# A change to a kernel

A Trainium2 kernel in Tile for eight cores. Each change is traced through the code before it is run; then its result is given, and at the end why.

## The inputs

From the reference program:

~~~python
kernel_name = 'mk_decoder_preln_d1_seqx_r2_ff607e'
~~~

The reference program's inputs, by name, type and shape, before any split over the cores:

~~~text
x: bfloat16 [16, 256, 512]
ctx_1024: bfloat16 [16, 256, 512]
L0_attn_W_in: bfloat16 [2048, 512]
L0_attn_conv_w: bfloat16 [1024, 4]
L0_attn_conv_b: bfloat16 [1024]
L0_attn_W_xproj: bfloat16 [33, 1024]
L0_attn_A_log: bfloat16 [16]
L0_attn_D_param: bfloat16 [1024]
L0_attn_W_out: bfloat16 [512, 1024]
L0_xattn_Wq: bfloat16 [512, 512]
L0_xattn_bq: bfloat16 [512]
L0_xattn_Wk: bfloat16 [512, 512]
L0_xattn_bk: bfloat16 [512]
L0_xattn_Wv: bfloat16 [512, 512]
L0_xattn_bv: bfloat16 [512]
L0_xattn_Wo: bfloat16 [512, 512]
L0_xattn_bo: bfloat16 [512]
L0_ffn_Wr: bfloat16 [512, 8]
L0_ffn_br: bfloat16 [8]
L0_ffn_W1: bfloat16 [8, 512, 2048]
L0_ffn_b1: bfloat16 [8, 2048]
L0_ffn_W2: bfloat16 [8, 2048, 512]
L0_ffn_b2: bfloat16 [8, 512]
~~~

## The kernel

This version passes the check below.

~~~python
import concourse.bass as bass
import concourse.tile as tile
from concourse import mybir
from concourse.libnrt import PhysicalAddress, get_dma_mask_from_physical, logical_to_physical_core_id
from concourse.masks import make_identity
ALL = ("core_a", "core_b", "hbm")
F32 = mybir.dt.float32
BF = mybir.dt.bfloat16
I32 = mybir.dt.int32
U32 = mybir.dt.uint32
OP = mybir.AluOpType
AF = mybir.ActivationFunctionType
X = mybir.AxisListType.X
GROUPS = [list(range(8))]
CAP = 615
def input_shard_spec():
    s = {"x": (ALL, None, None), "ctx_1024": (ALL, None, None)}
    s["L0_ffn_W1"] = (ALL, None, None)
    s["L0_ffn_W2"] = (ALL, None, None)
    s["L0_ffn_b1"] = (ALL, None)
    s["L0_ffn_b2"] = (ALL, None)
    return s
def kernel(tc, ins, outs):
    nc = tc.nc
    V, S, G, T = nc.vector, nc.scalar, nc.gpsimd, nc.tensor
    out = outs[0]
    cnt = [0]
    def evac(o, i):
        cnt[0] += 1
        if cnt[0] % 2:
            V.tensor_copy(out=o, in_=i)
        else:
            S.copy(out=o, in_=i)
    def bc(ap, axis, n):
        a = ap.unsqueeze(axis)
        sh = list(a.shape)
        sh[axis] = n
        return a.broadcast_to(sh)
    main = tc.sbuf_pool(name="main", bufs=1)
    dram = tc.tile_pool(name="dram", bufs=1, space=bass.MemoryType.DRAM)
    with main as mp, dram as dp:
        midp = tc.sbuf_pool(name="mid", bufs=1)
        mid = midp.__enter__()
        ident = mp.tile([128, 128], BF, name="ident")
        make_identity(nc, ident[:])
        ones = mp.tile([1, 512], BF, name="ones")
        G.memset(ones[:], 1.0)
        ones128 = mp.tile([128, 128], BF, name="ones128")
        G.memset(ones128[:], 1.0)
        zer = mid.tile([128, 2048], BF, name="zer")
        G.memset(zer[:], 0.0)
        ustrict = mp.tile([128, 128], BF, name="ustrict")
        G.affine_select(out=ustrict[:], in_=ones128[:], pattern=[[1, 128]], compare_op=OP.is_gt, fill=0.0,
                        base=0, channel_multiplier=-1)
        bmask = mid.tile([128, 8, 32], F32, name="bmask")
        G.memset(bmask[:], 1.0)
        G.affine_select(out=bmask[:], in_=bmask[:], pattern=[[-16, 8], [0, 32]], compare_op=OP.is_ge, fill=0.0,
                        base=0, channel_multiplier=1)
        G.affine_select(out=bmask[:], in_=bmask[:], pattern=[[16, 8], [0, 32]], compare_op=OP.is_ge, fill=0.0,
                        base=15, channel_multiplier=-1)
        sel = mid.tile([128, 8, 32], F32, name="sel")
        G.memset(sel[:], 0.0)
        G.tensor_copy(out=sel[:, :, 15:16], in_=bmask[:, :, 0:1])
        cmask = mid.tile([128, 2, 256], F32, name="cmask")
        G.memset(cmask[:], 1.0)
        G.affine_select(out=cmask[:], in_=cmask[:], pattern=[[-128, 2], [1, 256]], compare_op=OP.is_ge, fill=0.0,
                        base=0, channel_multiplier=-1)
        iota8 = mp.tile([128, 8], F32, name="iota8")
        G.iota(iota8[:], pattern=[[1, 8]], base=0, channel_multiplier=0, allow_small_or_imprecise_dtypes=True)
        iotab = mp.tile([128, 128], BF, name="iotab")
        G.iota(iotab[:], pattern=[[1, 128]], base=1, channel_multiplier=0, allow_small_or_imprecise_dtypes=True)
        iota16 = mp.tile([128, 16], F32, name="iota16")
        G.iota(iota16[:], pattern=[[1, 16]], base=1, channel_multiplier=0, allow_small_or_imprecise_dtypes=True)
        thr6 = mp.tile([128, 6], F32, name="thr6")
        G.iota(thr6[:], pattern=[[128, 6]], base=1, channel_multiplier=0, allow_small_or_imprecise_dtypes=True)
        G.memset(thr6[:, 5:6], float(CAP + 1))
        vals = mp.tile([128, 32, 6], F32, name="vals")
        G.iota(vals[:, :, 0], pattern=[[0, 32]], base=0, channel_multiplier=1, allow_small_or_imprecise_dtypes=True)
        G.iota(vals[:, :, 1].rearrange("p (r j) -> p r j", j=4), pattern=[[1, 8], [0, 4]], base=0,
               channel_multiplier=0, allow_small_or_imprecise_dtypes=True)
        G.iota(vals[:, :, 2].rearrange("p (r j) -> p r j", j=4), pattern=[[0, 8], [1, 4]], base=0,
               channel_multiplier=0, allow_small_or_imprecise_dtypes=True)
        G.memset(vals[:, :, 3], 1.0)
        xs = mid.tile([128, 4, 512], BF, name="xs")
        nc.sync.dma_start(out=xs[:], in_=ins["x"][:, :, :].rearrange("b t d -> (b t) d").rearrange("(p j) d -> p j d", j=4))
        b1 = mp.tile([128, 16], BF, name="b1")
        b2 = mp.tile([1, 512], BF, name="b2")
        bqk = mid.tile([128, 2, 4], BF, name="bqk")
        bvo = mid.tile([1, 2, 512], BF, name="bvo")
        Wr = mp.tile([128, 4, 8], BF, name="Wr")
        br = mp.tile([1, 8], BF, name="br")
        WoutT = mid.tile([128, 8, 512], BF, name="WoutT")
        WqT = mid.tile([128, 4, 512], BF, name="WqT")
        WkT = mid.tile([128, 4, 512], BF, name="WkT")
        WvT = mid.tile([128, 4, 512], BF, name="WvT")
        WoT = mid.tile([128, 4, 512], BF, name="WoT")
        x1 = mid.tile([128, 4, 512], F32, name="x1")
        kT = mid.tile([128, 4, 512], BF, name="kT")
        vaug = mid.tile([128, 4, 16, 33], BF, name="vaug")
        ydr = [dp.tile([4096, 256], BF, name=f"ydr{h}") for h in range(2)]
        xall = dp.tile([4096, 512], BF, name="xall")
        def ln(dst, src_tiles, pool):
            mv = pool.tile([128, 4, 2], F32, name="mv")
            for j in range(4):
                st = pool.tile([128, 6], F32, name="st")
                V.bn_stats(out=st[:], in_=src_tiles(j))
                V.bn_aggr(out=mv[:, j, :], in_=st[:])
            rs = pool.tile([128, 4], F32, name="rs")
            lv = pool.tile([128, 4], F32, name="lv")
            V.tensor_scalar(out=lv[:], in0=mv[:, :, 1], scalar1=1e-5, scalar2=None, op0=OP.add)
            S.activation(out=rs[:], in_=lv[:], func=AF.Ln)
            S.activation(out=rs[:], in_=rs[:], func=AF.Exp, scale=-0.5)
            for j in range(4):
                V.tensor_scalar(out=dst[:, j, :], in0=src_tiles(j), scalar1=mv[:, j, 0:1], scalar2=rs[:, j:j + 1],
                                op0=OP.subtract, op1=OP.mult)
        def act_T(dstT, src, ps, natural):
            for j0 in (0, 2):
                tp = ps.tile([128, 2, 4, 128], BF, name="tp")
                for jj in range(2):
                    for k in range(4):
                        T.transpose(out=tp[:, jj, k, :], in_=src[:, j0 + jj, k * 128:(k + 1) * 128], identity=ident[:])
                if natural:
                    for jj in range(2):
                        evac(dstT[:, :, (j0 + jj) * 128:(j0 + jj + 1) * 128], tp[:, jj])
                else:
                    for jj in range(2):
                        evac(dstT[:].rearrange("d k (p j) -> d k p j", j=4)[:, :, :, j0 + jj], tp[:, jj])
        def w_T(dst, raw, ntiles, nk, ps):
            kk = 8 // ntiles
            for k in range(0, nk, kk):
                tp = ps.tile([128, kk, ntiles, 128], BF, name="tp")
                for q in range(kk):
                    for o in range(ntiles):
                        T.transpose(out=tp[:, q, o, :], in_=raw[:, o, (k + q) * 128:(k + q + 1) * 128], identity=ident[:])
                evac(dst[:, k:k + kk, :], tp[:].rearrange("p k o q -> p k (o q)"))
        with tc.sbuf_pool(name="pa", bufs=1) as pa, tc.sbuf_pool(name="raw", bufs=6) as raw, tc.psum_pool(name="psA", bufs=1) as psA0, \
                tc.psum_pool(name="psT", bufs=2) as psT, tc.psum_pool(name="psM", bufs=4) as psM:
            Winr = []
            for h in range(4):
                Winr.append(raw.tile([128, 4, 512], BF, name="raw"))
                nc.sync.dma_start(out=Winr[h][:],
                                  in_=ins["L0_attn_W_in"][512 * h:512 * h + 512, :].rearrange("(o p) d -> p o d", p=128))
            cw = pa.tile([128, 8, 4], BF, name="cw")
            S.dma_start(out=cw[:], in_=ins["L0_attn_conv_w"][:, :].rearrange("(c p) k -> p c k", p=128))
            cbb = pa.tile([128, 8], BF, name="cbb")
            Db = pa.tile([128, 8], BF, name="Db")
            with nc.allow_non_contiguous_dma(reason="small"):
                S.dma_start(out=cbb[:], in_=ins["L0_attn_conv_b"][:].rearrange("(c p) -> p c", p=128))
                S.dma_start(out=Db[:], in_=ins["L0_attn_D_param"][:].rearrange("(c p) -> p c", p=128))
            alb = pa.tile([128, 1], BF, name="alb")
            with nc.allow_non_contiguous_dma(reason="small"):
                for i in range(8):
                    S.dma_start(out=alb[16 * i:16 * i + 16, :], in_=ins["L0_attn_A_log"][:].rearrange("(s o) -> s o", o=1))
            Wxr = pa.tile([33, 1024], BF, name="Wxr")
            S.dma_start(out=Wxr[:], in_=ins["L0_attn_W_xproj"][:, :])
            ctr = pa.tile([128, 4, 512], BF, name="ctr")
            nc.sync.dma_start(out=ctr[:], in_=ins["ctx_1024"][:, :, :].rearrange("b t d -> (b t) d").rearrange("(i p) d -> p i d", p=128))
            Woutr = []
            for h in range(2):
                Woutr.append(raw.tile([128, 2, 1024], BF, name="raw"))
                nc.sync.dma_start(out=Woutr[h][:], in_=ins["L0_attn_W_out"][256 * h:256 * h + 256, :].rearrange("(o p) d -> p o d", p=128))
            Wqr = []
            for i, n in enumerate(("Wk", "Wv", "Wq", "Wo")):
                Wqr.append(raw.tile([128, 4, 512], BF, name="raw"))
                nc.sync.dma_start(out=Wqr[i][:], in_=ins["L0_xattn_" + n][:, :].rearrange("(o p) d -> p o d", p=128))
            with nc.allow_non_contiguous_dma(reason="small"):
                S.dma_start(out=b1[:], in_=ins["L0_ffn_b1"][0].rearrange("(c p) -> p c", p=128))
                S.dma_start(out=bqk[:, 0, :], in_=ins["L0_xattn_bq"][:].rearrange("(c p) -> p c", p=128))
                S.dma_start(out=bqk[:, 1, :], in_=ins["L0_xattn_bk"][:].rearrange("(c p) -> p c", p=128))
                S.dma_start(out=Wr[:], in_=ins["L0_ffn_Wr"][:, :].rearrange("(k p) e -> p k e", p=128))
            S.dma_start(out=b2[:], in_=ins["L0_ffn_b2"][:, :])
            S.dma_start(out=bvo[:, 0, :], in_=ins["L0_xattn_bv"][:].rearrange("(o d) -> o d", o=1))
            S.dma_start(out=bvo[:, 1, :], in_=ins["L0_xattn_bo"][:].rearrange("(o d) -> o d", o=1))
            S.dma_start(out=br[:], in_=ins["L0_ffn_br"][:].rearrange("(o d) -> o d", o=1))
            for h in range(8):
                nc.sync.dma_start(out=ydr[h % 2][h // 2 * 1024:(h // 2 + 1) * 1024, :].rearrange("(p j) d -> p (j d)", j=8), in_=zer[:])
            xn = pa.tile([128, 4, 512], BF, name="xn")
            ln(xn, lambda j: xs[:, j, :], pa)
            xnT = pa.tile([128, 4, 512], BF, name="xnT")
            act_T(xnT, xn, psT, natural=False)
            WinT = pa.tile([128, 4, 2048], BF, name="WinT")
            for h in range(4):
                w_T(WinT[:, :, 512 * h:512 * h + 512], Winr[h], 4, 4, psT)
            diag = pa.tile([128, 8, 4, 128], BF, name="diag")
            cwf = pa.tile([128, 8, 4], F32, name="cwf")
            G.tensor_copy(out=cwf[:], in_=cw[:])
            for c in range(8):
                for k in range(4):
                    G.tensor_scalar(out=diag[:, c, k, :], in0=ident[:], scalar1=cwf[:, c, k:k + 1], scalar2=None, op0=OP.mult)
            cb = pa.tile([128, 8], F32, name="cb")
            V.tensor_copy(out=cb[:], in_=cbb[:])
            Dp = pa.tile([128, 8], F32, name="Dp")
            V.tensor_copy(out=Dp[:], in_=Db[:])
            Ac = pa.tile([128, 1], F32, name="Ac")
            S.activation(out=Ac[:], in_=alb[:], func=AF.Exp)
            V.tensor_scalar(out=Ac[:], in0=Ac[:], scalar1=-1.0, scalar2=None, op0=OP.mult)
            xp = pa.tile([128, 8, 2, 260], BF, name="xp")
            V.memset(xp[:, :, :, 0:4], 0.0)
            sz = pa.tile([128, 8, 512], BF, name="sz")
            xc = pa.tile([128, 8, 512], BF, name="xc")
            for c in range(8):
                ps = psM.tile([128, 512], F32, name="mm")
                for k in range(4):
                    T.matmul(ps[:], lhsT=WinT[:, k, c * 128:(c + 1) * 128], rhs=xnT[:, k, :], start=k == 0, stop=k == 3)
                V.tensor_copy(out=xp[:, c, :, 4:260], in_=ps[:].rearrange("p (b t) -> p b t", b=2))
                ps2 = psM.tile([128, 512], F32, name="mm")
                for k in range(4):
                    T.matmul(ps2[:].rearrange("p (b t) -> p b t", b=2), lhsT=diag[:, c, k, :], rhs=xp[:, c, :, 1 + k:257 + k],
                             start=k == 0, stop=k == 3)
                S.activation(out=xc[:, c, :], in_=ps2[:], func=AF.Silu, bias=cb[:, c:c + 1])
            for c in range(8):
                ps = psM.tile([128, 512], F32, name="mm")
                for k in range(4):
                    T.matmul(ps[:], lhsT=WinT[:, k, 1024 + c * 128:1024 + (c + 1) * 128], rhs=xnT[:, k, :], start=k == 0, stop=k == 3)
                S.activation(out=sz[:, c, :], in_=ps[:], func=AF.Silu)
            tpx = psT.tile([128, 8, 64], BF, name="tp")
            for c in range(8):
                T.transpose(out=tpx[:, c, 0:33], in_=Wxr[:, c * 128:(c + 1) * 128], identity=ident[0:33, 0:33])
            Wx = pa.tile([128, 8, 3, 128], BF, name="Wx")
            for w in range(2):
                V.tensor_copy(out=Wx[:, :, w, :].rearrange("p c (i s) -> p c i s", i=8), in_=bc(tpx[:, :, 16 * w:16 * w + 16], 2, 8))
            V.tensor_copy(out=Wx[:, :, 2, :], in_=tpx[:, :, 32:33].broadcast_to([128, 8, 128]))
            psd = []
            for w in (2, 0, 1):
                ps = psM.tile([128, 512], F32, name="mm")
                for c in range(8):
                    T.matmul(ps[:], lhsT=Wx[:, c, w, :], rhs=xc[:, c, :], start=c == 0, stop=c == 7)
                psd.append(ps)
            pdt, pB, pC = psd
            dt = pa.tile([128, 512], F32, name="dt")
            V.tensor_scalar(out=dt[:], in0=pdt[:], scalar1=20.0, scalar2=None, op0=OP.min)
            S.activation(out=dt[:], in_=dt[:], func=AF.Exp)
            S.activation(out=dt[:], in_=dt[:], func=AF.Ln, bias=1.0)
            V.tensor_scalar(out=dt[:], in0=dt[:], scalar1=0.001, scalar2=0.1, op0=OP.max, op1=OP.min)
            la = pa.tile([128, 512], F32, name="la")
            V.tensor_scalar(out=la[:], in0=dt[:], scalar1=Ac[:, 0:1], scalar2=-20.0, op0=OP.mult, op1=OP.max)
            zf = pa.tile([128, 256], F32, name="zf")
            G.memset(zf[:], 0.0)
            cum = pa.tile([128, 512], F32, name="cum")
            an = pa.tile([128, 2], F32, name="an")
            tmp = pa.tile([128, 256], F32, name="tmp")
            eL = pa.tile([128, 512], F32, name="eL")
            eR = pa.tile([128, 512], F32, name="eR")
            for b in range(2):
                bs = slice(b * 256, b * 256 + 256)
                V.tensor_tensor_scan(out=cum[:, bs], data0=la[:, bs], data1=zf[:], initial=0.0, op0=OP.add, op1=OP.add)
                V.tensor_tensor(out=tmp[:], in0=cum[:, bs], in1=sel[:].rearrange("p i u -> p (i u)"), op=OP.mult)
                V.tensor_reduce(out=an[:, b:b + 1], in_=tmp[:], axis=X, op=OP.add)
                V.tensor_scalar(out=eL[:, bs], in0=cum[:, bs], scalar1=an[:, b:b + 1], scalar2=40.0, op0=OP.subtract, op1=OP.min)
                V.tensor_scalar(out=eR[:, bs], in0=cum[:, bs], scalar1=an[:, b:b + 1], scalar2=-40.0, op0=OP.subtract, op1=OP.max)
            S.activation(out=eL[:], in_=eL[:], func=AF.Exp)
            S.activation(out=eR[:], in_=eR[:], func=AF.Exp, scale=-1.0)
            Bb = pa.tile([128, 512], F32, name="Bb")
            V.tensor_tensor(out=Bb[:], in0=pB[:], in1=dt[:], op=OP.mult)
            V.tensor_scalar(out=Bb[:], in0=Bb[:], scalar1=-10.0, scalar2=10.0, op0=OP.max, op1=OP.min)
            Rm = pa.tile([128, 512], BF, name="Rm")
            V.tensor_tensor(out=Rm[:], in0=Bb[:], in1=eR[:], op=OP.mult)
            Lm = pa.tile([128, 512], BF, name="Lm")
            for b in range(2):
                bs = slice(b * 256, b * 256 + 256)
                G.tensor_tensor(out=eL[:, bs], in0=eL[:, bs], in1=bmask[:].rearrange("p i u -> p (i u)"), op=OP.mult)
            V.tensor_tensor(out=Lm[:], in0=pC[:], in1=eL[:], op=OP.mult)
            MT = pa.tile([128, 2, 2, 256], BF, name="MT")
            for b in range(2):
                for kt in range(2):
                    ps = psM.tile([128, 512], F32, name="mm")
                    T.matmul(ps[:, 0:256], lhsT=Rm[:, b * 256 + kt * 128:b * 256 + kt * 128 + 128], rhs=Lm[:, b * 256:b * 256 + 256],
                             start=True, stop=True)
                    V.tensor_tensor(out=MT[:, b, kt, :], in0=ps[:, 0:256], in1=cmask[:, kt, :], op=OP.mult)
            xct = pa.tile([128, 4, 1024], BF, name="xct")
            for i in range(4):
                tp = psT.tile([128, 8, 128], BF, name="tp")
                for c in range(8):
                    T.transpose(out=tp[:, c, :], in_=xc[:, c, i * 128:(i + 1) * 128], identity=ident[:])
                evac(xct[:, i, :], tp[:].rearrange("p c q -> p (c q)"))
            for h in range(2):
                w_T(WoutT[:, :, 256 * h:256 * h + 256], Woutr[h], 2, 8, psT)
            y2 = sz
            for c in range(8):
                ps = psM.tile([128, 512], F32, name="mm")
                for b in range(2):
                    T.matmul(ps[:, b * 256:b * 256 + 256], lhsT=xct[:, 2 * b, c * 128:(c + 1) * 128], rhs=MT[:, b, 0, :], start=True, stop=False)
                    T.matmul(ps[:, b * 256 + 128:b * 256 + 256], lhsT=xct[:, 2 * b + 1, c * 128:(c + 1) * 128], rhs=MT[:, b, 1, 128:256], start=False, stop=True)
                V.tensor_tensor(out=sz[:, c, :], in0=ps[:], in1=sz[:, c, :], op=OP.mult)
                V.scalar_tensor_tensor(out=y2[:, c, :], in0=xc[:, c, :], scalar=Dp[:, c:c + 1], in1=sz[:, c, :], op0=OP.mult, op1=OP.add)
            for j in range(4):
                ps = psM.tile([128, 512], F32, name="mm")
                for c in range(8):
                    T.matmul(ps[:], lhsT=y2[:, c, :].rearrange("p (t j) -> p t j", j=4)[:, :, j], rhs=WoutT[:, c, :], start=c == 0, stop=c == 7)
                V.tensor_tensor(out=x1[:, j, :], in0=ps[:], in1=xs[:, j, :], op=OP.add)
            for dst, i in ((WkT, 0), (WvT, 1), (WqT, 2), (WoT, 3)):
                w_T(dst, Wqr[i], 4, 4, psT)
            ctT = pa.tile([128, 4, 512], BF, name="ctT", tag="xn")
            act_T(ctT, ctr, psT, natural=True)
            bkf = pa.tile([128, 4], F32, name="bkf")
            V.tensor_copy(out=bkf[:], in_=bqk[:, 1, :])
            for m in range(4):
                ps = psM.tile([128, 512], F32, name="mm")
                for k in range(4):
                    T.matmul(ps[:], lhsT=WkT[:, k, m * 128:(m + 1) * 128], rhs=ctT[:, k, :], start=k == 0, stop=k == 3)
                S.activation(out=kT[:, m, :], in_=ps[:], func=AF.Identity, bias=bkf[:, m:m + 1])
            G.memset(vaug[:, :, :, 32:33], 1.0)
            for i in range(4):
                ps = psM.tile([128, 512], F32, name="mm")
                for k in range(4):
                    T.matmul(ps[:], lhsT=ctT[:, k, i * 128:(i + 1) * 128], rhs=WvT[:, k, :], start=k == 0, stop=False)
                T.matmul(ps[:], lhsT=ones[:, 0:128], rhs=bvo[:, 0, :], start=False, stop=True)
                V.tensor_copy(out=vaug[:, i, :, 0:32], in_=ps[:].rearrange("p (h d) -> p h d", d=32))
        with tc.sbuf_pool(name="late", bufs=1, side="right") as lp:
            W1 = lp.tile([128, 4, 2048], BF, name="W1")
            W2 = lp.tile([128, 16, 512], BF, name="W2")
            x2 = lp.tile([128, 4, 512], F32, name="x2")
            nc.sync.dma_start(out=W1[:], in_=ins["L0_ffn_W1"][0].rearrange("(k p) h -> p k h", p=128))
            nc.sync.dma_start(out=W2[:], in_=ins["L0_ffn_W2"][0].rearrange("(k p) h -> p k h", p=128))
            with tc.sbuf_pool(name="pb", bufs=1) as pb, tc.sbuf_pool(name="pe", bufs=4) as pe:
                x1n = pb.tile([128, 4, 512], BF, name="x1n")
                ln(x1n, lambda j: x1[:, j, :], pb)
                x1nT = pb.tile([128, 4, 512], BF, name="x1nT")
                qT = pb.tile([128, 4, 512], BF, name="qT")
                bqf = pb.tile([128, 4], F32, name="bqf")
                isq = 1.0 / (32.0 ** 0.5)
                V.tensor_scalar(out=bqf[:], in0=bqk[:, 0, :], scalar1=isq, scalar2=None, op0=OP.mult)
                cc = pb.tile([128, 4, 512], BF, name="cc")
                ccT = pb.tile([128, 4, 512], BF, name="ccT")
                with tc.psum_pool(name="psT2", bufs=2) as psT, tc.psum_pool(name="psM2", bufs=2) as psM:
                    act_T(x1nT, x1n, psT, natural=False)
                    for m in range(4):
                        ps = psM.tile([128, 512], F32, name="mm")
                        for k in range(4):
                            T.matmul(ps[:], lhsT=WqT[:, k, m * 128:(m + 1) * 128], rhs=x1nT[:, k, :], start=k == 0, stop=k == 3)
                        S.activation(out=qT[:, m, :], in_=ps[:], func=AF.Identity, bias=bqf[:, m:m + 1], scale=isq)
                with tc.psum_pool(name="psS", bufs=2) as psS, tc.psum_pool(name="psO", bufs=1) as psO:
                    for b in range(2):
                        for half in range(2):
                            po = [psO.tile([128, 8, 64], F32, name=f"po{qt}_{half}") for qt in range(2)]
                            for hg in (2 * half, 2 * half + 1):
                                for rp in range(2):
                                    sc = psS.tile([128, 2, 512], F32, name="sc")
                                    for kt in range(2):
                                        for ri in range(2):
                                            r = rp * 2 + ri
                                            T.matmul(sc[:, ri, kt * 256:kt * 256 + 256],
                                                     lhsT=kT[32 * r:32 * r + 32, hg, b * 256 + kt * 128:b * 256 + kt * 128 + 128],
                                                     rhs=qT[32 * r:32 * r + 32, hg, b * 256:b * 256 + 256], start=True, stop=True)
                                    ex = pe.tile([128, 2, 512], BF, name="ex")
                                    S.activation(out=ex[:], in_=sc[:], func=AF.Exp)
                                    for ri in range(2):
                                        h = hg * 4 + rp * 2 + ri
                                        for qt in range(2):
                                            for kt in range(2):
                                                T.matmul(po[qt][:, h % 8, 0:33], lhsT=ex[:, ri, kt * 256 + qt * 128:kt * 256 + qt * 128 + 128],
                                                         rhs=vaug[:, 2 * b + kt, h, :], start=kt == 0, stop=kt == 1)
                            for qt in range(2):
                                rec = pe.tile([128, 8], F32, name="rec")
                                V.reciprocal(out=rec[:], in_=po[qt][:, :, 32])
                                V.tensor_tensor(out=cc[:, 2 * b + qt, half * 256:half * 256 + 256].rearrange("p (h d) -> p h d", d=32),
                                                in0=po[qt][:, :, 0:32], in1=bc(rec[:], 2, 32), op=OP.mult)
                with tc.psum_pool(name="psT3", bufs=2) as psT, tc.psum_pool(name="psM3", bufs=4) as psM:
                    act_T(ccT, cc, psT, natural=True)
                    for j in range(4):
                        ps = psM.tile([128, 512], F32, name="mm")
                        for m in range(4):
                            T.matmul(ps[:], lhsT=ccT[:, m, :].rearrange("p (t j) -> p t j", j=4)[:, :, j], rhs=WoT[:, m, :], start=m == 0, stop=False)
                        T.matmul(ps[:], lhsT=ones[:, 0:128], rhs=bvo[:, 1, :], start=False, stop=True)
                        V.tensor_tensor(out=x2[:, j, :], in0=ps[:], in1=x1[:, j, :], op=OP.add)
            midp.__exit__(None, None, None)
            with tc.sbuf_pool(name="pc", bufs=1) as pc:
                x3 = pc.tile([128, 4, 512], BF, name="x3")
                gx = pc.tile([128, 8, 4], F32, name="gx")
                gm = pc.tile([128, 8, 4], F32, name="gm")
                with tc.psum_pool(name="psT4", bufs=2) as psT, tc.psum_pool(name="psM4", bufs=1) as psM:
                    ln(x3, lambda j: x2[:, j, :], pc)
                    x3T = pc.tile([128, 4, 512], BF, name="x3T")
                    act_T(x3T, x3, psT, natural=True)
                    pl = psM.tile([128, 4, 8], F32, name="pl")
                    for j in range(4):
                        for k in range(4):
                            T.matmul(pl[:, j, :], lhsT=x3T[:, k, j * 128:(j + 1) * 128], rhs=Wr[:, k, :], start=k == 0, stop=False)
                        T.matmul(pl[:, j, :], lhsT=ones[:, 0:128], rhs=br[:], start=False, stop=True)
                    lg = pc.tile([128, 4, 8], F32, name="lg")
                    V.tensor_copy(out=lg[:], in_=pl[:])
                    mx = pc.tile([128, 4, 8], F32, name="mx")
                    mi = pc.tile([128, 4, 8], U32, name="mi")
                    for j in range(4):
                        V.max(out=mx[:, j, :], in_=lg[:, j, :])
                        V.max_index(out=mi[:, j, :], in_max=mx[:, j, :], in_values=lg[:, j, :])
                    lm = pc.tile([128, 4, 8], F32, name="lm")
                    V.tensor_tensor(out=lm[:], in0=mx[:], in1=mx[:, :, 0:1].broadcast_to([128, 4, 8]), op=OP.subtract)
                    S.activation(out=lm[:], in_=lm[:], func=AF.Exp)
                    sm = pc.tile([128, 4], F32, name="sm")
                    V.tensor_reduce(out=sm[:], in_=lm[:], axis=X, op=OP.add)
                    V.reciprocal(out=sm[:], in_=sm[:])
                    g2 = pc.tile([128, 4, 2], F32, name="g2")
                    V.tensor_tensor(out=g2[:], in0=lm[:, :, 0:2], in1=bc(sm[:], 2, 2), op=OP.mult)
                    mif = pc.tile([128, 4, 2], F32, name="mif")
                    V.tensor_copy(out=mif[:], in_=mi[:, :, 0:2])
                    ge2 = pc.tile([128, 2, 8, 4], F32, name="ge2")
                    for k in range(2):
                        V.tensor_tensor(out=ge2[:, k], in0=bc(iota8[:], 2, 4), in1=bc(mif[:, :, k], 1, 8), op=OP.is_equal)
                        V.tensor_tensor(out=ge2[:, k], in0=ge2[:, k], in1=bc(g2[:, :, k], 1, 8), op=OP.mult)
                    V.tensor_tensor(out=gx[:], in0=ge2[:, 0], in1=ge2[:, 1], op=OP.add)
                with tc.collective(replica_groups=GROUPS, shared_outs=[gm[:], xall[:]], sems=2) as cl:
                    sg, sx = cl.sems
                    n1 = cl.remote_dma_broadcast_einops(gm[:], gx[:], remote_sem=sg, rearrange="R P S F -> S P R F")
                    n2 = cl.remote_dma_broadcast_einops(xall[:, :].rearrange("(q j) d -> q (j d)", j=4), x3[:].rearrange("p j d -> p (j d)"),
                                                        remote_sem=sx, repeat="R p c -> S (R p) c")
                    cl.wait_inc(sg, n1, acquire=[gm[:]])
                    cl.wait_inc(sx, n2, acquire=[xall[:]])
                psC = tc.psum_pool(name="psC", bufs=1)
                with psC as psC:
                    g = gm[:].rearrange("p r j -> p (r j)")
                    lo = pc.tile([128, 1], F32, name="lo")
                    V.memset(lo[:], 0.0)
                    for it in range(4):
                        step = 16.0 ** -(it + 1)
                        th = pc.tile([128, 16], F32, name=f"th{it}")
                        V.tensor_scalar(out=th[:], in0=iota16[:], scalar1=step, scalar2=lo[:, 0:1], op0=OP.mult, op1=OP.add)
                        cmp = pc.tile([128, 16, 32], BF, name=f"cmp{it}")
                        V.tensor_tensor(out=cmp[:], in0=bc(g, 1, 16), in1=bc(th[:], 2, 32), op=OP.is_ge)
                        pk = psC.tile([128, 16, 32], F32, name="pk")
                        T.matmul(pk[:].rearrange("p a b -> p (a b)"), lhsT=ones128[:], rhs=cmp[:].rearrange("p a b -> p (a b)"), start=True, stop=True)
                        ct = pc.tile([128, 16], F32, name=f"ct{it}")
                        V.tensor_reduce(out=ct[:], in_=pk[:], axis=X, op=OP.add)
                        V.scalar_tensor_tensor(out=ct[:], in0=ct[:], scalar=CAP - 0.5, in1=th[:], op0=OP.is_ge, op1=OP.mult)
                        mt = pc.tile([128, 1], F32, name=f"mt{it}")
                        V.tensor_reduce(out=mt[:], in_=ct[:], axis=X, op=OP.max)
                        lo2 = pc.tile([128, 1], F32, name=f"lo{it}")
                        V.tensor_tensor(out=lo2[:], in0=mt[:], in1=lo[:], op=OP.max)
                        lo = lo2
                    hi = pc.tile([128, 1], F32, name="hi")
                    V.tensor_scalar(out=hi[:], in0=lo[:], scalar1=16.0 ** -4, scalar2=None, op0=OP.add)
                    V.tensor_scalar(out=lo[:], in0=lo[:], scalar1=1e-30, scalar2=None, op0=OP.max)
                    cls = pc.tile([128, 2, 32], F32, name="cls")
                    V.tensor_scalar(out=cls[:, 0, :], in0=g, scalar1=hi[:, 0:1], scalar2=None, op0=OP.is_ge)
                    V.scalar_tensor_tensor(out=cls[:, 1, :], in0=g, scalar=lo[:, 0:1], in1=cls[:, 0, :], op0=OP.is_ge, op1=OP.subtract)
                    rsum = pc.tile([128, 16], BF, name="rsum")
                    with nc.allow_low_precision(reason="counts up to 4"):
                        V.tensor_reduce(out=rsum[:], in_=cls[:].rearrange("p a (r j) -> p (a r) j", j=4), axis=X, op=OP.add)
                    pp = psC.tile([128, 2, 16], F32, name="pp")
                    T.matmul(pp[:, 0, :], lhsT=ustrict[:], rhs=rsum[:], start=True, stop=True)
                    T.matmul(pp[:, 1, :], lhsT=ones128[:], rhs=rsum[:], start=True, stop=True)
                    xsn = pc.tile([128, 64], F32, name="xsn")
                    zc = pc.tile([128, 64], F32, name="zc")
                    V.memset(zc[:], 0.0)
                    cf = cls[:].rearrange("p a c -> p (a c)")
                    V.tensor_tensor_scan(out=xsn[:], data0=cf, data1=zc[:], initial=0.0, op0=OP.add, op1=OP.add)
                    V.tensor_tensor(out=xsn[:], in0=xsn[:], in1=cf, op=OP.subtract)
                    tot = pc.tile([128, 16], F32, name="tot")
                    V.tensor_copy(out=tot[:], in_=pp[:, 1, :])
                    sct = pc.tile([128, 16], F32, name="sct")
                    V.tensor_tensor_scan(out=sct[:], data0=tot[:], data1=zc[:, 0:16], initial=0.0, op0=OP.add, op1=OP.add)
                    V.tensor_tensor(out=sct[:], in0=sct[:], in1=tot[:], op=OP.subtract)
                    V.tensor_tensor(out=sct[:], in0=sct[:], in1=pp[:, 0, :], op=OP.add)
                    x4 = xsn[:].rearrange("p (a j) -> p a j", j=4)
                    V.tensor_tensor(out=sct[:], in0=sct[:], in1=x4[:, :, 0], op=OP.subtract)
                    V.tensor_tensor(out=x4, in0=x4, in1=bc(sct[:], 2, 4), op=OP.add)
                    V.scalar_tensor_tensor(out=xsn[:], in0=xsn[:], scalar=1.0, in1=cf, op0=OP.add, op1=OP.mult)
                    sl = pc.tile([128, 32], F32, name="sl")
                    V.tensor_tensor(out=sl[:], in0=xsn[:, 0:32], in1=xsn[:, 32:64], op=OP.add)
                    ge = pc.tile([128, 32, 6], F32, name="ge")
                    V.tensor_tensor(out=ge[:], in0=bc(sl[:], 2, 6), in1=bc(thr6[:], 1, 32), op=OP.is_ge)
                    asum = pc.tile([128, 32], F32, name="asum")
                    V.tensor_reduce(out=asum[:], in_=ge[:, :, 1:5], axis=X, op=OP.add)
                    bb = pc.tile([128, 32], BF, name="bb")
                    V.scalar_tensor_tensor(out=bb[:], in0=asum[:], scalar=-128.0, in1=sl[:], op0=OP.mult, op1=OP.add)
                    oa = pc.tile([128, 32, 5], F32, name="oa")
                    V.tensor_tensor(out=oa[:], in0=ge[:, :, 0:5], in1=ge[:, :, 1:6], op=OP.subtract)
                    ghb = pc.tile([128, 32], BF, name="ghb")
                    V.tensor_copy(out=ghb[:], in_=g)
                    V.tensor_copy(out=vals[:, :, 4], in_=ghb[:])
                    V.tensor_tensor(out=vals[:, :, 5], in0=g, in1=ghb[:], op=OP.subtract)
                    rv = pc.tile([128, 32, 5, 6], BF, name="rv")
                    V.tensor_tensor(out=rv[:], in0=bc(oa[:], 3, 6), in1=bc(vals[:], 2, 5), op=OP.mult)
                    ohb = pc.tile([128, 32, 128], BF, name="ohb")
                    pi = psC.tile([128, 5, 6], F32, name="pi")
                    for q in range(4):
                        V.tensor_tensor(out=ohb[:, 8 * q:8 * q + 8, :], in0=bc(iotab[:], 1, 8), in1=bc(bb[:, 8 * q:8 * q + 8], 2, 128), op=OP.is_equal)
                        for c in range(8 * q, 8 * q + 8):
                            T.matmul(pi[:].rearrange("p a b -> p (a b)"), lhsT=ohb[:, c, :], rhs=rv[:, c].rearrange("p a b -> p (a b)"),
                                     start=c == 0, stop=c == 31)
                    pis = pc.tile([128, 5, 6], F32, name="pis")
                    V.tensor_copy(out=pis[:], in_=pi[:])
                    gate = pc.tile([128, 5], F32, name="gate")
                    V.tensor_tensor(out=gate[:], in0=pis[:, :, 4], in1=pis[:, :, 5], op=OP.add)
                    ixf = pc.tile([128, 5], F32, name="ixf")
                    V.scalar_tensor_tensor(out=ixf[:], in0=pis[:, :, 0], scalar=4.0, in1=pis[:, :, 2], op0=OP.mult, op1=OP.add)
                    V.scalar_tensor_tensor(out=ixf[:], in0=pis[:, :, 1], scalar=512.0, in1=ixf[:], op0=OP.mult, op1=OP.add)
                    V.scalar_tensor_tensor(out=ixf[:], in0=pis[:, :, 3], scalar=-8192.0, in1=ixf[:], op0=OP.mult, op1=OP.add)
                    idx = pc.tile([128, 5], I32, name="idx")
                    V.tensor_scalar(out=idx[:], in0=ixf[:], scalar1=8192.0, scalar2=None, op0=OP.add)
                with tc.psum_pool(name="psT5", bufs=2) as psT, tc.psum_pool(name="psM5", bufs=4) as psM, tc.sbuf_pool(name="pd", bufs=1) as pd:
                    xg = pd.tile([128, 5, 512], BF, name="xg")
                    G.memset(xg[:], 0.0)
                    for a in range(5):
                        G.indirect_dma_start(out=xg[:, a, :], out_offset=None, in_=xall[:, :],
                                             in_offset=bass.IndirectOffsetOnAxis(ap=idx[:, a:a + 1].bitcast(U32), axis=0),
                                             bounds_check=4095, oob_is_err=False)
                    xgT = pd.tile([128, 4, 640], BF, name="xgT")
                    for a in range(5):
                        tp = psT.tile([128, 4, 128], BF, name="tp")
                        for k in range(4):
                            T.transpose(out=tp[:, k, :], in_=xg[:, a, k * 128:(k + 1) * 128], identity=ident[:])
                        evac(xgT[:, :, a * 128:(a + 1) * 128], tp[:])
                    b1f = pd.tile([128, 16], F32, name="b1f")
                    V.tensor_copy(out=b1f[:], in_=b1[:])
                    hT = pd.tile([128, 16, 640], BF, name="hT")
                    for (n0, n1_) in ((0, 512), (512, 640)):
                        for m in range(16):
                            ps = psM.tile([128, 512], F32, name="mm")
                            for k in range(4):
                                T.matmul(ps[:, 0:n1_ - n0], lhsT=W1[:, k, m * 128:(m + 1) * 128], rhs=xgT[:, k, n0:n1_], start=k == 0, stop=k == 3)
                            S.activation(out=hT[:, m, n0:n1_], in_=ps[:, 0:n1_ - n0], func=AF.Silu, bias=b1f[:, m:m + 1])
                    og = [pd.tile([128, 5, 256], BF, name=f"og{h}") for h in range(2)]
                    rx = [pd.tile([128, 8, 1024], BF, name=f"rx{h}") for h in range(2)]
                    fin = [pd.tile([128, 4, 256], BF, name=f"fin{h}") for h in range(2)]
                    fa = [pd.tile([128, 7, 1024], BF, name=f"fa{h}") for h in range(2)]
                    of = out[:, :, :].rearrange("b t d -> (b t) d").rearrange("(r p j) d -> p r j d", r=8, p=128)
                    def w2_half(h):
                        cs = slice(256 * h, 256 * h + 256)
                        for a in range(5):
                            ps = psM.tile([128, 256], F32, name="mm")
                            for m in range(16):
                                T.matmul(ps[:], lhsT=hT[:, m, a * 128:(a + 1) * 128], rhs=W2[:, m, cs], start=m == 0, stop=False)
                            T.matmul(ps[:], lhsT=ones[:, 0:128], rhs=b2[:, cs], start=False, stop=True)
                            V.tensor_scalar(out=og[h][:, a, :], in0=ps[:], scalar1=gate[:, a:a + 1], scalar2=None, op0=OP.mult)
                            G.indirect_dma_start(out=ydr[h][:, :], out_offset=bass.IndirectOffsetOnAxis(ap=idx[:, a:a + 1].bitcast(U32), axis=0),
                                                 in_=og[h][:, a, :], in_offset=None, bounds_check=4095, oob_is_err=False)
                    def exch(cl, h):
                        return cl.remote_dma_broadcast_einops(rx[h][:], ydr[h][:, :].rearrange("(q j) d -> q (j d)", j=4),
                                                              remote_sem=cl.sems[h], rearrange="R (S p) c -> S p R c")
                    def to_rank0(cl, h):
                        for arm in tc.SwitchCoreId([mybir.EngineType.Pool, mybir.EngineType.SP, mybir.EngineType.Activation], n=128):
                            rank = arm.logical % 8
                            if rank:
                                src = arm.pa.phys
                                dst = PhysicalAddress.from_phys(logical_to_physical_core_id(arm.logical - rank, 0, trn_type="TRN2"))
                                cl.remote_dma(fa[h][:, rank - 1, :], fin[h][:].rearrange("p j d -> p (j d)"), remote_sem=cl.sems[2 + h], pid=dst.pnc,
                                              routing_id=dst.rid, dma_engine_mask=get_dma_mask_from_physical(src, dst.phys))
                            else:
                                inc = 0
                                for r in range(1, 8):
                                    o = logical_to_physical_core_id(arm.logical + r, 0, trn_type="TRN2")
                                    inc += bin(get_dma_mask_from_physical(o, arm.pa.phys)).count("1")
                                cl.wait_inc(cl.sems[2 + h], inc, acquire=[fa[h][:]])
                                cs = slice(256 * h, 256 * h + 256)
                                nc.sync.dma_start(out=of[:, 0, :, cs], in_=fin[h][:])
                                fv = fa[h][:].rearrange("p r (j d) -> p r j d", j=4)
                                for r in range(1, 8):
                                    (nc.sync if r % 2 else S).dma_start(out=of[:, r, :, cs], in_=fv[:, r - 1])
                    with tc.collective(replica_groups=GROUPS, shared_outs=[rx[0][:], rx[1][:], fa[0][:], fa[1][:]], sems=4) as cl:
                        w2_half(0)
                        na = exch(cl, 0)
                        cl.wait_inc(cl.sems[0], na, acquire=[rx[0][:]])
                        w2_half(1)
                        nb = exch(cl, 1)
                        cl.wait_inc(cl.sems[1], nb, acquire=[rx[1][:]])
                        V.tensor_tensor(out=rx[0][:, 0:4, :], in0=rx[0][:, 0:4, :], in1=rx[0][:, 4:8, :], op=OP.add)
                        V.tensor_tensor(out=rx[0][:, 0:2, :], in0=rx[0][:, 0:2, :], in1=rx[0][:, 2:4, :], op=OP.add)
                        V.tensor_tensor(out=rx[0][:, 0, :], in0=rx[0][:, 0, :], in1=rx[0][:, 1, :], op=OP.add)
                        V.tensor_tensor(out=fin[0][:], in0=rx[0][:, 0, :].rearrange("p (j d) -> p j d", j=4), in1=x2[:, :, 0:256], op=OP.add)
                        to_rank0(cl, 0)
                        for q in range(2):
                            ps = psM.tile([128, 2, 256], F32, name="mm")
                            for r in range(8):
                                T.matmul(ps[:].rearrange("p j d -> p (j d)"), lhsT=ident[:], rhs=rx[1][:, r, q * 512:q * 512 + 512], start=r == 0, stop=r == 7)
                            V.tensor_tensor(out=fin[1][:, 2 * q:2 * q + 2, :], in0=ps[:], in1=x2[:, 2 * q:2 * q + 2, 256:512], op=OP.add)
                        to_rank0(cl, 1)
~~~

## The check

Each version is built for the chip and then run in the instruction-level simulator with its race detector on. The run must end, and the outputs must be finite and agree with the reference within bounds. A version can fail by a data race, a semaphore race, a deadlock, NaN or inf, wrong values, a read of memory that it has not written, or a refusal by the build. The simulator fills memory that was never written with NaN and refuses most reads of bytes that still belong to an earlier tile. Tile gives a tile its slot at its first write; tiles of one tag take their slots in the order in which the code first writes them, while other ready work may be reordered; a deadlock over slots is found when the kernel is built.

## Change 1, to the kernel above

~~~diff
--- before.py
+++ after.py
@@ -517,14 +517,18 @@
                     of = out[:, :, :].rearrange("b t d -> (b t) d").rearrange("(r p j) d -> p r j d", r=8, p=128)
                     def w2_half(h):
                         cs = slice(256 * h, 256 * h + 256)
+                        earlier = []
                         for a in range(5):
                             ps = psM.tile([128, 256], F32, name="mm")
                             for m in range(16):
                                 T.matmul(ps[:], lhsT=hT[:, m, a * 128:(a + 1) * 128], rhs=W2[:, m, cs], start=m == 0, stop=False)
                             T.matmul(ps[:], lhsT=ones[:, 0:128], rhs=b2[:, cs], start=False, stop=True)
                             V.tensor_scalar(out=og[h][:, a, :], in0=ps[:], scalar1=gate[:, a:a + 1], scalar2=None, op0=OP.mult)
-                            G.indirect_dma_start(out=ydr[h][:, :], out_offset=bass.IndirectOffsetOnAxis(ap=idx[:, a:a + 1].bitcast(U32), axis=0),
+                            w = G.indirect_dma_start(out=ydr[h][:, :], out_offset=bass.IndirectOffsetOnAxis(ap=idx[:, a:a + 1].bitcast(U32), axis=0),
                                                  in_=og[h][:, a, :], in_offset=None, bounds_check=4095, oob_is_err=False)
+                            for e in earlier:
+                                tc.declare_no_dep(w.ins, e.ins, reason="each token has one slot of an expert: the rows differ")
+                            earlier.append(w)
                     def exch(cl, h):
                         return cl.remote_dma_broadcast_einops(rx[h][:], ydr[h][:, :].rearrange("(q j) d -> q (j d)", j=4),
                                                               remote_sem=cl.sems[h], rearrange="R (S p) c -> S p R c")
@@ -535,7 +539,11 @@
                                 src = arm.pa.phys
                                 dst = PhysicalAddress.from_phys(logical_to_physical_core_id(arm.logical - rank, 0, trn_type="TRN2"))
                                 cl.remote_dma(fa[h][:, rank - 1, :], fin[h][:].rearrange("p j d -> p (j d)"), remote_sem=cl.sems[2 + h], pid=dst.pnc,
-                                              routing_id=dst.rid, dma_engine_mask=get_dma_mask_from_physical(src, dst.phys))
+                                              routing_id=dst.rid, dma_engine_mask=get_dma_mask_from_physical(src, dst.phys), local_sem=cl.sems[4 + h])
+                                if h:
+                                    n = bin(get_dma_mask_from_physical(src, dst.phys)).count("1")
+                                    for q in range(2):
+                                        cl.wait_inc(cl.sems[4 + q], n, acquire_for_writing=[fin[q][:]], block_collective=True)
                             else:
                                 inc = 0
                                 for r in range(1, 8):
@@ -547,21 +555,23 @@
                                 fv = fa[h][:].rearrange("p r (j d) -> p r j d", j=4)
                                 for r in range(1, 8):
                                     (nc.sync if r % 2 else S).dma_start(out=of[:, r, :, cs], in_=fv[:, r - 1])
-                    with tc.collective(replica_groups=GROUPS, shared_outs=[rx[0][:], rx[1][:], fa[0][:], fa[1][:]], sems=4) as cl:
+                    with tc.collective(replica_groups=GROUPS, shared_outs=[rx[0][:], rx[1][:], fa[0][:], fa[1][:]], sems=6) as cl:
                         w2_half(0)
                         na = exch(cl, 0)
                         cl.wait_inc(cl.sems[0], na, acquire=[rx[0][:]])
                         w2_half(1)
                         nb = exch(cl, 1)
                         cl.wait_inc(cl.sems[1], nb, acquire=[rx[1][:]])
-                        V.tensor_tensor(out=rx[0][:, 0:4, :], in0=rx[0][:, 0:4, :], in1=rx[0][:, 4:8, :], op=OP.add)
-                        V.tensor_tensor(out=rx[0][:, 0:2, :], in0=rx[0][:, 0:2, :], in1=rx[0][:, 2:4, :], op=OP.add)
-                        V.tensor_tensor(out=rx[0][:, 0, :], in0=rx[0][:, 0, :], in1=rx[0][:, 1, :], op=OP.add)
-                        V.tensor_tensor(out=fin[0][:], in0=rx[0][:, 0, :].rearrange("p (j d) -> p j d", j=4), in1=x2[:, :, 0:256], op=OP.add)
+                        def tree(r, dst, x):
+                            V.tensor_tensor(out=r[:, 0:4, :], in0=r[:, 0:4, :], in1=r[:, 4:8, :], op=OP.add)
+                            V.tensor_tensor(out=r[:, 0:2, :], in0=r[:, 0:2, :], in1=r[:, 2:4, :], op=OP.add)
+                            V.tensor_tensor(out=r[:, 0, :], in0=r[:, 0, :], in1=r[:, 1, :], op=OP.add)
+                            V.tensor_tensor(out=dst, in0=r[:, 0, :].rearrange("p (j d) -> p j d", d=256), in1=x, op=OP.add)
+                        tree(rx[0][:], fin[0][:], x2[:, :, 0:256])
                         to_rank0(cl, 0)
-                        for q in range(2):
-                            ps = psM.tile([128, 2, 256], F32, name="mm")
-                            for r in range(8):
-                                T.matmul(ps[:].rearrange("p j d -> p (j d)"), lhsT=ident[:], rhs=rx[1][:, r, q * 512:q * 512 + 512], start=r == 0, stop=r == 7)
-                            V.tensor_tensor(out=fin[1][:, 2 * q:2 * q + 2, :], in0=ps[:], in1=x2[:, 2 * q:2 * q + 2, 256:512], op=OP.add)
+                        ps = psM.tile([128, 2, 256], F32, name="mm")
+                        for r in range(8):
+                            T.matmul(ps[:].rearrange("p j d -> p (j d)"), lhsT=ident[:], rhs=rx[1][:, r, 512:1024], start=r == 0, stop=r == 7)
+                        tree(rx[1][:, :, 0:512], fin[1][:, 0:2, :], x2[:, 0:2, 256:512])
+                        V.tensor_tensor(out=fin[1][:, 2:4, :], in0=ps[:], in1=x2[:, 2:4, 256:512], op=OP.add)
                         to_rank0(cl, 1)
~~~

### Trace

1. The hunks in order.
 - `w2_half`: the five scatters into `ydr[h]` get `declare_no_dep` between each later and each earlier one. Touches `ydr[h]`, `og[h]`, `idx`.
 - `to_rank0`, sender arm: `remote_dma` gains `local_sem=cl.sems[4 + h]`. With h = 1, two waits on `cl.sems[4]` and `cl.sems[5]` for n, `acquire_for_writing=[fin[q][:]]`, `block_collective=True`.
 - The collective: `sems=4` becomes 6.
 - `tree` replaces the four VectorE adds for half 0. Half 1 is split: PE sums columns 512:1024 of `rx[1]`, VectorE sums columns 0:512 in place, then `fin[1][:, 2:4]` comes from PSUM.

2. Scatter rows. Are the five scatters of one half disjoint? `idx` = 4·p + j + 512·r − 8192·count + 8192. A filled slot has count 1, so the index is 512r + 4p + j, a token number 0..4095. An empty slot gives 8192, beyond `bounds_check=4095`, and is dropped with `oob_is_err=False`. A token's slot `sl` is one number: `cls[:,0]` and `cls[:,1]` are exclusive because the second subtracts the first, and `xsn` is multiplied by `cf`. The exclusive running count makes slots unique, 1..615 kept by `thr6` column 5 = 616. Slot s maps to column a = number of thresholds 129, 257, 385, 513 reached, and bb = s − 128a in 1..128. One token appears in one (a, lane) pair, so rows do not repeat across a. The write-write pairs touch different rows.

3. Does dropping these edges lose any order that is needed? Zero fill of `ydr[h]` from `zer` comes far earlier; each scatter keeps its own dependence on it, since only pairs within `earlier` are declared. The exchange `exch(cl, h)` reads all of `ydr[h]`. Formerly the last scatter could stand for all through the chain; now the reader needs an edge to each of the five. Tile records accesses by history, and a dependence tracker that keeps only the last overlapping writer would lose four. Each pair is declared independent pairwise (a = 4 against 0..3, a = 3 against 0..2, and so on: 10 pairs), which is the form a per-pair dependence record needs. How the record treats covered writers is not printed. All five go out on the one GpSimd queue, and the Trainium skill's DMA page says that two DMAs through the same engine are not ordered in their writes; edges to all five would close this.

4. Would the race detector see the scatters as whole-tensor writes? Their `out=ydr[h][:, :]` names the full tensor, with rows given at run time. A simulator that executes the indices can use real rows; which it uses is not printed. `declare_no_dep` is a named facility with a reason string, made for such a case. The suspicion stays as a residual risk. Operands: `w.ins` is the instruction of the returned handle; five per half, with `earlier` reset on each call, so half 0 and half 1 are never crossed.

5. Sender arms, counting the semaphores. Call h = 0 on ranks 1..7: one `remote_dma` increments `sems[2]` at rank 0 and `sems[4]` locally. Call h = 1: `sems[3]` remotely, `sems[5]` locally. Then q = 0 waits `sems[4]` by n and q = 1 waits `sems[5]` by n. n is the popcount of `get_dma_mask_from_physical(src, dst.phys)`, the same mask passed to both DMAs, and `src`, `dst` depend only on the rank, so n suits both. The remote count `inc` at rank 0 already uses one per mask bit; the local count by the same rule agrees with n, unless a local semaphore counts differently, which is not printed. Each semaphore has one DMA and one wait, so no other increment can satisfy it.

6. Rank 0: does anything increment `sems[4]` or `sems[5]` there? Its arm has no `remote_dma`, and local semaphores are on the sender. So the arm's own code neither increments nor waits. Indices 4 and 5 lie within `sems=6`.

7. Can the new waits hang? They sit in the sender arm after its h = 1 `remote_dma`. The DMA writes rank 0's `fa[h]`, which rank 0 need not consume before the write lands. `fa` is in `shared_outs`, one slot per rank (`rank - 1`), one write per half. Nothing at rank 0 waits on a signal sent after these waits. The wait on `sems[4]` in the h = 1 arm comes after the h = 0 issue in an earlier switch. No cycle.

8. What do the waits order? `acquire_for_writing=[fin[q][:]]` marks `fin` reusable after the outgoing read. The new waits add ordering. `fin[0]` is not written again in the collective: `tree(rx[0]...)` writes `fin[0]`, then half 1 writes only `fin[1]`. No write of `fin[h]` overlaps its send. An `acquire_for_writing` on a local tile not listed in `shared_outs` is natural, as `fin` is only a source.

9. Half 0 tree. `tree(rx[0][:], fin[0][:], x2[:, :, 0:256])`: `r[:, 0:4, :]` is [128, 4, 1024]; same three adds. The last view: `r[:, 0, :]` is 1024 wide, `d=256` gives j = 4, matching `fin[0]` [128, 4, 256] and x2 [128, 4, 256]. Identical to before. `r` is an AP sliced again; the code elsewhere slices APs (`x4[:, :, 0]`).

10. Half 1. PE: `ps` [128, 2, 256] F32 is 2048 bytes, one bank; 8 matmuls of rhs [128, 512] from `rx[1][:, r, 512:1024]`, start at r = 0, stop at 7. Columns 512:1024 are j = 2, 3. VectorE: `rx[1][:, :, 0:512]` is [128, 8, 512], j = 0, 1. First add [128, 4, 512], then [128, 2, 512], then [128, 512]; last view j = 2, d = 256, `dst` `fin[1][:, 0:2, :]`, `x2[:, 0:2, 256:512]`, all [128, 2, 256]. Then `fin[1][:, 2:4]` = ps + `x2[:, 2:4, 256:512]`. Correct columns.

11. Does the in-place tree touch bytes that PE reads? VectorE writes columns 0:512, PE reads 512:1024 of every r: byte ranges 0..1023 and 1024..2047 in each 2048-byte row, disjoint. If the tracker were coarse it would only add order. In-place `out` equals `in0` exactly, and `tensor_tensor` has no 2-port mode per the Trainium skill's VectorE page, so no half-split overlap arises. Both inputs start at partition 0. One PSUM input in the final add.

12. Accuracy of half 1's sum in bf16. Each token's value is nonzero only at ranks where its expert chose it, at most two of eight, since only the top 2 gates are nonzero. The tree then rounds one sum to bf16, as half 0 already does. Error around 2^-9 relative; `fin` is bf16 anyway. The intended bounds carry it on half the columns already.

13. PSUM slots and space. `ps` uses tag "mm" of `psM5`, four slots; one tile replaces two. SBUF adds nothing. Two more semaphores are small against the 256 on the core, of which some are reserved.

14. Weighing. Arithmetic, shapes and semaphore counts hold. The riskiest new access is the exchange's read of `ydr[h]` after five scatters that are no longer chained, with the distinct rows from `sl` closing the write-write side; the reader edge rests on unseen tracking. Second is the local semaphore count, closed by `dma_engine_mask` and n using one mask. The forecast is a pass, with a data race as the chief alternative.

Verdict before the run: it passes the check (chance of passing: 77 in 100).

### Result

The version passed the check.

## Why change 1 passed

A near version failed with a semaphore race:

~~~text
concourse.bass_interp.WorkerRaceCondition: Worker process crashed during simulation: 2 (exit code 1), 3 (exit code 1), 4 (exit code 1), 5 (exit code 1), 6 (exit code 1), 7 (exit code 1), 8 (exit code 1)
Worker 2 raised bass_rust.SemaphoreRace: Pool (I-6984) clears semaphore 107:collective_6_88 from 16 to 0 but is not ordered after these increments of it, which may then land after it:
Pool (I-2177) (incremented it to 16)
(The other workers' errors are in this exception's `raised`, and on stderr.)
~~~

From that version to this one:

~~~diff
--- before.py
+++ after.py
@@ -541,4 +541,8 @@
                                 cl.remote_dma(fa[h][:, rank - 1, :], fin[h][:].rearrange("p j d -> p (j d)"), remote_sem=cl.sems[2 + h], pid=dst.pnc,
                                               routing_id=dst.rid, dma_engine_mask=get_dma_mask_from_physical(src, dst.phys), local_sem=cl.sems[4 + h])
+                                if h:
+                                    n = bin(get_dma_mask_from_physical(src, dst.phys)).count("1")
+                                    for q in range(2):
+                                        cl.wait_inc(cl.sems[4 + q], n, acquire_for_writing=[fin[q][:]], block_collective=True)
                             else:
                                 inc = 0
~~~

The riskiest addition is `local_sem=cl.sems[4 + h]` on the sends to rank 0: each send now raises a semaphore on its own core, and that semaphore is cleared later. The rule, from the message, is that a clear must be ordered after every increment of what it clears.

The near version had the `local_sem` without the waits. Workers 2 to 8 crashed; the printed one, worker 2, reports that Pool (I-6984) clears `collective_6_88` "from 16 to 0" while not ordered after Pool (I-2177), which raised it to 16. The message names neither the send nor the slot, but the lines that differ only add waits for `cl.sems[4]` and `cl.sems[5]`, and with them the race is gone: the semaphore is one of those two, and I-2177 is the send that raises it. Worker 1 is not listed, which fits rank 0, whose arm sends nothing.

This version adds, in the sender's h = 1 arm, `cl.wait_inc(cl.sems[4 + q], n, acquire_for_writing=[fin[q][:]], block_collective=True)` for q = 0 and 1. A plain `wait_inc` only announces a count, for which, among others, later writes of the named buffer (here there are none) and the end of the kernel wait; the near version announced none for these two semaphores, so nothing waited for their increments. With `block_collective=True` the wait also runs on Pool where it stands. Both semaphores thus reach n before Pool goes on to the clear. n is the popcount of the mask given as `dma_engine_mask`, and each semaphore has one send.

The trace in hindsight. The forecast was right. Steps 5 to 7 decided it: one send and one wait per local semaphore, n from the mask, no cycle. But the trace never asked about the clear, which the near run shows is what the waits protect; step 8 treats them as ordering reuse of `fin`, and step 14 ranks the scatters riskiest.



Steps 3 and 4 left the reader edges and the detector's view of the scatters to unseen tracking; step 5 left the local count unprinted. The pass settles these for the checker: the five scatters declared independent raise no race, and the waits are met by n. It settles nothing about the scatters on a chip, where distinct rows (step 2) carry the write pairs.

To carry over. When a send in a collective gains a `local_sem`, check that a `wait_inc` announces that count on each sending core, so that something waits for it before the semaphore is cleared; here `block_collective=True` makes Pool itself wait.
